# A change to a kernel

A Trainium2 kernel in raw Bass. Each change is traced through the code before it is run; then its result is given, and at the end why.

## The inputs

From the reference program:

~~~python
kernel_name = 'mk_seq_postln_d1_jaxref_r4_1a4246'
~~~

The reference program's inputs, by name, type and shape:

~~~text
L0_attn_hidden_states: float32 [16, 512, 256]
L0_attn_Wq: float32 [256, 256]
L0_attn_Wk: float32 [256, 256]
L0_attn_Wv: float32 [256, 256]
L0_attn_Wb: float32 [4, 256]
L0_attn_qconv_w: float32 [256, 4]
L0_attn_kconv_w: float32 [256, 4]
L0_attn_vconv_w: float32 [256, 4]
L0_attn_fir_short_w: float32 [4, 64, 3]
L0_attn_fir_long_w: float32 [4, 64, 63]
L0_attn_gate_w1: float32 [512, 288]
L0_attn_gate_b1: float32 [512]
L0_attn_gate_w2: float32 [16, 512]
L0_attn_log_temp: float32 [4]
L0_attn_base_bias: float32 [4, 4]
L0_attn_floor_raw: float32 [4, 4]
L0_attn_onorm_w: float32 [64]
L0_attn_Wo: float32 [256, 256]
L0_ffn_router_w: float32 [256, 8]
L0_ffn_router_b: float32 [8]
L0_ffn_we_gate: float32 [8, 256, 256]
L0_ffn_we_up: float32 [8, 256, 256]
L0_ffn_we_down: float32 [8, 256, 256]
~~~

## The kernel

This version passes the check below. Parts that the changes do not touch are left out, as marked.

~~~python
from contextlib import ExitStack
import concourse.bass as bass
from concourse import mybir
F32 = mybir.dt.float32
F32R = mybir.dt.float32r
BF16 = mybir.dt.bfloat16
U32 = mybir.dt.uint32
I32 = mybir.dt.int32
ALU = mybir.AluOpType
ACT = mybir.ActivationFunctionType
AX = mybir.AxisListType
P = 128
BATCH, SEQ, D = 16, 512, 256
HEADS, DH = 4, 64
TOKENS = BATCH * SEQ
TILES = TOKENS // P
TPB = SEQ // P
CH = D // P
# ... lines 19 to 26 left out
def need(eng, sem, value):
    if isinstance(value, int) and value <= 0:
        return
    eng.wait_ge(sem, value)
def hold(eng, sem, value):
    need(eng, sem, value)
    if not isinstance(value, int):
# ... lines 34 to 41 left out
def conv_and_fir(nc, t):
    G = BATCH * CH
    HALF = P // 2
    TB, RV, NF, XB, LAG = 8, 4, 3, 4, 4
    QUAD = OCT // 2
    OCTETS = D // OCT
    with ExitStack() as ctx:
        def sb(name, shape, dt=F32):
            return ctx.enter_context(nc.sbuf_tensor("A_" + name, shape, dt))
# ... lines 51 to 53 left out
        def sem(name):
            sems.append(nc.alloc_semaphore(name="A_" + name))
            return sems[-1]
# ... lines 57 to 65 left out
        work = sb("work", [P, XB * CH * SEQ + 2 * SEQ + 3 * (HALF + SEQ) + 3 * SEQ])
# ... lines 67 to 69 left out
        place = [0]
        def part(n):
            place[0] += n
            return work[:, place[0] - n:place[0]]
        x_t = part(XB * CH * SEQ).rearrange("p (u c n) -> p u c n", u=XB, c=CH)
# ... lines 75 to 83 left out
        x_in = [sem(f"x_in{i}") for i in range(XB)]
# ... lines 85 to 99 left out
        windows = bass.AP(t["fir_long"].tensor, 0, [[OCT, P], [FPAD * OCT, OCTETS], [1, HALF * OCT]])
# ... lines 101 to 104 left out
        def turned_range(n):
            s, m = n // CH, n % CH
            return slice(m * P, (m + 1) * P), slice(s * TPB, (s + 1) * TPB)
        with nc.Block() as block:
            @block.sync
            def _(sp):
# ... lines 111 to 114 left out
                for s in range(BATCH + LAG):
                    if s < BATCH:
                        need(sp, projected, CH * (s - XB + 1))
                        sp.dma_start(x_t[:, s % XB], xd[:, :, s * SEQ:(s + 1) * SEQ]).then_inc(x_in[s % XB], 16)
                    q = s - LAG
                    if q >= 0:
                        rows = slice(q * TPB, (q + 1) * TPB)
# ... lines 122 to 135 left out
            def _(pool):
# ... lines 137 to 146 left out
                def short_middle(n):
# ... lines 148 to 150 left out
                    pool.tensor_tensor(mid, v_t[:, u, HALF:HALF + SEQ - 1],
                                       fw[:, n % CH, 1:2].to_broadcast([P, SEQ - 1]), ALU.mult).then_inc(sh_prod, 1)
# ... lines 153 to 168 left out
            def _(pe):
                pe.wait_ge(weights_in, 48)
                pe.wait_ge(pool_ok, 3)
                def project(n):
                    s, m = n // CH, n % CH
                    pe.wait_ge(x_in[s % XB], 16 * (s // XB + 1))
                    need(pe, taps, 3 * (n - 1))
                    for c in range(CH):
                        mm = nc.tensor.matmul(ps_x[n % 2][:], wv[:, c, m * P:(m + 1) * P],
                                              x_t[:, s % XB, c, :], start=c == 0, stop=c == CH - 1)
# ... lines 179 to 273 left out
            def _(dve):
                dve.wait_ge(weights_in, 48)
                def rest_taps(n):
                    dve.wait_ge(tap3, n + 1)
                    for k in range(1, TAPS):
                        need(dve, taps, 3 * n + k - 1)
                        nc.vector.scalar_tensor_tensor(
                            conv[:, n % 2, k:], ps_x[n % 2][:, :SEQ - k], cw[:, n % CH, 3 - k:4 - k],
                            conv[:, n % 2, k:], ALU.mult, ALU.add).then_inc(taps, 1)
                def short_middle(n):
                    u = n % 3
                    dve.wait_ge(sh_start, n + 1)
                    nc.vector.scalar_tensor_tensor(
                        sh_t[:, u, 1:], v_t[:, u, HALF:HALF + SEQ - 1], fw[:, n % CH, 1:2], sh_t[:, u, 1:],
                        ALU.mult, ALU.add).then_inc(sh_own, 1)
                def short_last(n):
# ... lines 290 to 295 left out
                    nc.vector.scalar_tensor_tensor(
                        sh_t[:, u, 2:], v_t[:, u, HALF:HALF + SEQ - 2], fw[:, n % CH, 0:1], sh_t[:, u, 2:],
                        ALU.mult, ALU.add).then_inc(sh_ready, 1)
# ... lines 299 to 320 left out
NEXP, TOPK = 8, 2
# ... lines 322 to 330 left out
ROW = D + 8
TOK2, SECOND, LEAN = D, D + 1, D + 2
def dispatch(pool, t, x1, slot_u, done):
    for b in range(2):
        for j in range(TPB):
            for k in range(TOPK):
                c = (b * TPB + j) * TOPK + k
                pool.indirect_dma_start(t["xs_d"][:, :], bass.IndirectOffsetOnAxis(ap=slot_u[:, c:c + 1], axis=0),
                                        x1[:, b, j, :], None).then_inc(done, 16)
def delta_and_gate(nc, t, keep):
    with ExitStack() as ctx:
        def sb(name, shape, dt=F32):
            return ctx.enter_context(nc.sbuf_tensor("B_" + name, shape, dt))
        def ps(name, shape=(P, 512)):
            return ctx.enter_context(nc.psum_tensor("B_ps_" + name, list(shape), F32))
        def sem(name):
            return ctx.enter_context(nc.semaphore("B_" + name))
# ... lines 348 to 355 left out
        before = sb("before", [P, P], BF16); ones = sb("ones", [P, P], BF16)
# ... lines 357 to 380 left out
        rl = sb("rl", [P, PT, NEXP]); mx8 = sb("mx8", [P, PT, 8]); mi8 = sb("mi8", [P, PT, 8], U32)
# ... lines 382 to 396 left out
        sl_in = [sem(f"short_long_in{i}") for i in range(2)]; x_in = [sem(f"x_in{i}") for i in range(2)]
# ... lines 398 to 431 left out
        def hp(h):
            return slice((h % 2) * DH, (h % 2 + 1) * DH)
        with nc.Block() as block:
            @block.sync
            def _(sp):
# ... lines 437 to 449 left out
                def load_xa(p):
                    hold(sp, beta_mm, p)
                    hold(sp, projected, 8 * p)
                    sp.dma_start(xa[:], xd[:, :, bass.ds(p * PTOK, PTOK)]).then_inc(xa_in, 16)
                by_half = t["long_d"].rearrange("h j (a t c) -> h j a t c", a=2, c=DH)
                def load_paths(i):
                    hold(sp, o_turned, 4 * i)
                    for b in range(2):
                        r = bass.ds(i * PT + b * TPB, TPB)
# ... lines 459 to 463 left out
                def load_x1(i):
                    hold(sp, scattered, 16 * PT * TOPK * i)
                    hold(sp, x1_out, 32 * i)
                    for b in range(2):
                        r = bass.ds(i * PT + b * TPB, TPB)
                        sp.dma_start(x1[:, b, :, 0:D], tok("x")[:, r, :]).then_inc(x_in[b], 16)
                def load_xg(i, b):
# ... lines 471 to 475 left out
                    sp.dma_start(xg[b], xd[:, :, bass.ds(i * PTOK + b * SEQ, SEQ)]).then_inc(xg_in[b], 16)
                def load_v(i):
                    hold(sp, mixd, 4 * i)
                    sp.dma_start(v_tok[:], tok("v_d")[:, bass.ds(i * PT, PT), :]).then_inc(v_in, 16)
                def solve_dmas(p):
                    for k in a_kept:
                        hold(sp, k, 4 * (p + 1))
                    for k in range(NBLK):
                        s = slice(k * BLK, (k + 1) * BLK)
# ... lines 485 to 488 left out
                def solved_dmas(p):
# ... lines 490 to 495 left out
                    for k in (1, 3):
                        s = slice(k * BLK, (k + 1) * BLK)
                        sp.dma_start(mt[s, :, s], t["scr_xt"][s].rearrange("u k i -> k u i")).then_inc(mt_in[0], 16)
                def store_x1(i):
                    hold(sp, x1_ok, i + 1)
                    for b in range(2):
                        sp.dma_start(tok("x1_d")[:, bass.ds(i * PT + b * TPB, TPB), :], x1[:, b, :, 0:D]).then_inc(x1_out, 16)
# ... lines 503 to 508 left out
                def step(i, has_prev, has_next, has_after):
                    load_xg(i, 0)
                    if has_prev:
                        store_x1(i - 1)
                    load_xg(i, 1)
                    if has_next:
                        solve_dmas(i + 1)
                    if has_after:
                        load_xa(i + 2)
                    if has_next:
                        solved_dmas(i + 1)
                    if has_next:
                        load_v(i + 1)
                    load_x1(i)
                    if has_next:
                        load_paths(i + 1)
                step(0, False, True, True)
                with sp.Fori(1, PAIRS - 2) as i:
                    step(i, True, True, True)
                step(PAIRS - 2, True, True, False)
                step(PAIRS - 1, True, False, False)
# ... lines 530 to 536 left out
            def _(pool):
# ... lines 538 to 561 left out
                def fill_blocks(p):
# ... lines 563 to 565 left out
                    for k in range(FILLS - 1):
                        half = BLK >> (k + 1)
                        above = bass.AP(whole.tensor, whole.offset + half,
                                        [whole.ap[0], [2 * half * (BLK + 1), 1 << k], [BLK, half], [1, half]])
                        pool.memset(above, 0.0).then_inc(masked, 1)
                    diagonal = bass.AP(whole.tensor, whole.offset, [whole.ap[0], [BLK + 1, BLK]])
# ... lines 572 to 579 left out
                def scatter(i):
                    pool.wait_ge(rt, RT * (i + 1))
                    pool.wait_ge(leaned, i + 1)
                    pool.nop(nofuse=True)
                    dispatch(pool, t, x1, slot_u, scattered)
# ... lines 585 to 590 left out
                def step(i, has_prev, has_next):
                    if has_next:
                        fill_blocks(i + 1)
                    if has_prev:
                        scatter(i - 1)
                    if has_next:
                        mask_at(i + 1)
                step(0, False, True)
                with pool.Fori(1, PAIRS - 1) as i:
                    step(i, True, True)
                step(PAIRS - 1, True, False)
                pool.wait_ge(scattered, 16 * PT * TOPK * (PAIRS - 1))
            @block.tensor
            def _(pe):
# ... lines 605 to 631 left out
                def betas(p):
                    need(pe, beta_ok, 2 * p)
                    need(pe, rn_ok, 2 * p)
                    if not isinstance(p, int) or p > 1:
# ... lines 636 to 648 left out
                def turn_k(p, j):
                    b, m = j // CH, j % CH
                    for q in range(TPB):
                        s = slice((b * TPB + q) * P, (b * TPB + q + 1) * P)
# ... lines 653 to 655 left out
                def a_products(p, jj):
                    for c in range(4):
                        s = slice((2 * jj + c // 2) * P, (2 * jj + c // 2 + 1) * P)
# ... lines 659 to 663 left out
                def at_products(p, jj):
                    for c in range(4):
                        s = slice((2 * jj + c // 2) * P, (2 * jj + c // 2 + 1) * P)
# ... lines 667 to 721 left out
                def merges(i, has_next):
# ... lines 723 to 741 left out
                    for bank, u0 in ((B4, 0), (B5, 16)):
                        for u in range(u0, u0 + 16):
                            for q in range(2):
                                s = slice(q * 64, q * 64 + 32)
# ... lines 746 to 782 left out
                def from_state(i, s):
                    pe.wait_ge(r_s, 6 * i + 2 * s)
                    for c in range(4):
                        b, m = c // 2, c % 2
                        tl = slice((b * TPB + s) * P, (b * TPB + s + 1) * P)
# ... lines 788 to 790 left out
                    for c in range(4):
                        b, m = c // 2, c % 2
                        tl = slice((b * TPB + s) * P, (b * TPB + s + 1) * P)
# ... lines 794 to 919 left out
                def rank(i):
                    pe.wait_ge(rt, RT * i + 7)
                    pe.wait_ge(rn_ok, 2 * min(i + 3, PAIRS) if isinstance(i, int) else 2 * (i + 3))
# ... lines 923 to 943 left out
                def step(i, has_prev, has_next):
                    if has_next:
                        hold(pe, x_out, 16 * (i + 1))
                        project(i + 1, 0)
                    merges(i, has_next)
                    pe.wait_ge(m_dve, 9 * (i + 1))
                    solve_rows(i, 0)
                    pe.wait_ge(m_act, 9 * (i + 1))
                    if has_prev:
                        turn_mix(i - 1)
                    recur(i, has_prev, has_next)
                    if has_next:
                        stage1b(i + 1, i - 1 if has_prev else None)
                    else:
                        router(i - 1)
                        turn_routes(i - 1)
                        rank(i - 1)
                    for b in range(2):
                        gate(i, b, has_prev, has_next)
                    if has_next:
                        at_first(i + 1)
                    for b in range(2):
                        turn_logits(i, b, has_prev, has_next)
                    if has_next:
                        at_rest(i + 1)
                step(0, False, True)
                with pe.Fori(1, PAIRS - 1) as i:
                    step(i, True, True)
                step(PAIRS - 1, True, False)
# ... lines 973 to 982 left out
            def _(act):
# ... lines 984 to 1020 left out
                def keep_routes(i):
                    act.wait_ge(rt_mm, i + 1)
                    act.wait_ge(beta_turned, min(i + 3, PAIRS) if isinstance(i, int) else i + 3)
# ... lines 1024 to 1064 left out
                def merge(i, k):
# ... lines 1066 to 1070 left out
                    if k == 0:
                        for q in range(2):
                            s = slice(q * 64, q * 64 + 32)
                            cp(z1[s, 16:32, :], c(B3[s, :]))
                    elif k == 1:
                        for q in range(2):
                            s = slice(q * 64, q * 64 + 32)
# ... lines 1078 to 1121 left out
                def lean(i):
                    act.wait_ge(rt, RT * i + 5)
                    A(x1[:].rearrange("p b t c -> p (b t) c")[:, :, LEAN], lead[:], ACT.Tanh, scale=0.5).then_inc(leaned, 1)
                def gate(i, b, has_prev):
# ... lines 1126 to 1130 left out
                    for c in range(HID_CH):
                        act.wait_ge(gate_mm, 4 * half + c + 1)
                        A(hid[:, c, :], X[c % 2][:], ACT.Gelu, bias=b1[:, c:c + 1]).then_inc(gelu_ok, 1)
                        if has_prev and b == 0 and c == 1:
                            lean(i - 1)
# ... lines 1136 to 1146 left out
                def load_solved(p):
                    hold(act, x_out, 16 * (p + 1))
                    for k in (0, 2, 1):
                        s = slice(k * BLK, (k + 1) * BLK)
# ... lines 1151 to 1153 left out
                    for k in (0, 2):
                        s = slice(k * BLK, (k + 1) * BLK)
# ... lines 1156 to 1210 left out
                def step(i, has_prev, has_next, has_after):
                    recur(i, has_prev, has_next)
                    if has_next:
                        stage1b(i + 1, i - 1 if has_prev else None)
                    else:
                        keep_routes(i - 1)
                    for b in range(2):
                        gate(i, b, has_prev)
                    if has_next:
                        keep_at(i + 1)
                    merge_and_mix(i, has_next, has_after)
                step(0, False, True, True)
                with act.Fori(1, PAIRS - 2) as i:
                    step(i, True, True, True)
                step(PAIRS - 2, True, True, False)
                step(PAIRS - 1, True, False, False)
# ... lines 1227 to 1232 left out
                lean(PAIRS - 1)
            @block.vector
            def _(dve):
# ... lines 1236 to 1239 left out
                V.tensor_scalar(wo[:], wo[:], onw[:, 0:1], None, ALU.mult).then_inc(dve_c, 1)
# ... lines 1241 to 1244 left out
                V.tensor_scalar(base8[:], iota8[:], float(CAP), None, ALU.mult).then_inc(dve_c, 1)
                dve.wait_ge(act_c, 3)
                V.tensor_scalar(floor16[:], floor16[:], 0.05, None, ALU.mult).then_inc(dve_c, 1)
# ... lines 1248 to 1251 left out
                low = slice(2 * STATS, 3 * STATS)
# ... lines 1253 to 1256 left out
                def taps_of(p, g):
                    gg = g % 4
                    dve.wait_ge(tap3, 8 * p + g + 1)
                    for k in range(1, TAPS):
                        need(dve, taps, 24 * p + 3 * g + k - 1)
                        V.scalar_tensor_tensor(conv[:, g % 2, k:], X[g % 2][:, :SEQ - k],
                                               cw[:, g // 4, gg % CH, 3 - k:4 - k], conv[:, g % 2, k:],
                                               ALU.mult, ALU.add).then_inc(taps, 1)
# ... lines 1265 to 1269 left out
                def keep_k(p, j):
# ... lines 1271 to 1273 left out
                    V.tensor_tensor(
                        k_tok[:, b * TPB:(b + 1) * TPB, m * P:(m + 1) * P].rearrange("p t (h d) -> p t h d", d=DH),
                        (TR, B2)[j % 2][:].rearrange("p (t h d) -> p t h d", h=2, d=DH),
                        rk_.unsqueeze(3).to_broadcast([P, TPB, 2, DH]), ALU.mult).then_inc(k_kept, 1)
                def stage1b(p, last=None, first=False):
# ... lines 1279 to 1284 left out
                    V.tensor_scalar(beta[:], tanh, 0.5, 0.5, ALU.mult, ALU.add).then_inc(beta_ok, 1)
                    V.tensor_scalar(nbeta[:], tanh, -0.5, -0.5, ALU.mult, ALU.add).then_inc(beta_ok, 1)
# ... lines 1287 to 1291 left out
                    def keep_even(jj):
                        ts = slice(2 * jj, 2 * jj + 2)
                        dve.wait_ge(a_mm, 8 * p + 2 * jj + 1)
                        V.tensor_tensor(a_sb[:, ts, 0::2, :],
                                        (B2, B4)[jj % 2][:].rearrange("p (t m s) -> p t m s", t=2, m=2),
                                        nbeta[:, ts, 0::2].unsqueeze(3).to_broadcast([P, 2, 2, P]),
                                        ALU.mult).then_inc(a_kept[0], 1)
# ... lines 1299 to 1311 left out
                    if last is not None:
                        place(last)
                def solver(p):
# ... lines 1315 to 1318 left out
                    for j in range(1, BLK - 1):
                        left = BLK - 1 - j
                        need(dve, solve, k)
                        V.tensor_tensor(zt[:, 0:left, 0:j], z[:, j + 1:, j:j + 1].to_broadcast([P, left, j]),
                                        z[:, j:j + 1, 0:j].to_broadcast([P, left, j]), ALU.mult).then_inc(solve, 1)
# ... lines 1324 to 1329 left out
                def merge(i, k):
# ... lines 1331 to 1335 left out
                    if k == 0:
                        for q in range(2):
                            s = slice(q * 64, q * 64 + 32)
                            cp(z1[s, 0:16, :], c(B2[s, :]))
                    elif k == 1:
                        for q in range(2):
                            s = slice(q * 64, q * 64 + 32)
# ... lines 1343 to 1360 left out
                def recur(i, has_prev, has_next):
# ... lines 1362 to 1366 left out
                    def residual(s):
# ... lines 1368 to 1371 left out
                        V.tensor_tensor(r_sb, r_sb, bb[:, :, s, :].unsqueeze(3).to_broadcast([P, 2, HEADS, DH]),
                                        ALU.mult).then_inc(r_r, 1)
                    def state(s):
# ... lines 1375 to 1377 left out
                        for q in range(2):
                            hs = slice(q * DH, (q + 1) * DH)
# ... lines 1380 to 1385 left out
                    def output(s):
                        dve.wait_ge(r_o, 4 * i + s + 1)
                        V.tensor_tensor(dl[:, :, s, :].rearrange("p b (h d) -> p b h d", d=DH),
                                        B4[:].rearrange("p (b h d) -> p b h d", h=HEADS, d=DH),
                                        qn[:, :, s, :].unsqueeze(3).to_broadcast([P, 2, HEADS, DH]),
                                        ALU.mult).then_inc(r_out, 1)
# ... lines 1392 to 1445 left out
                def stats(i):
# ... lines 1447 to 1455 left out
                    V.scalar_tensor_tensor(dm[:], dm[:], 0.25, dm[:], ALU.mult, ALU.mult).then_inc(st_dve, 1)
                    V.tensor_scalar(g[:, :, :, 0], g[:, :, :, 0], 0.5, None, ALU.mult).then_inc(st_dve, 1)
                    dve.wait_ge(st_dve, c + 6)
                    V.scalar_tensor_tensor(g[:, :, :, 1], g[:, :, :, 1], 1.0 / DH, dm[:], ALU.mult,
# ... lines 1460 to 1465 left out
                def softmax(i):
# ... lines 1467 to 1474 left out
                    V.tensor_tensor(t4(lg), t4(lg), itemp[:].unsqueeze(1).unsqueeze(3).to_broadcast([P, PT, HEADS, PATHS]),
                                    ALU.mult).then_inc(sm_dve, 1)
# ... lines 1477 to 1485 left out
                    V.tensor_tensor(lg[:], lg[:], r32[:].unsqueeze(2).to_broadcast(g3), ALU.mult).then_inc(sm_dve, 1)
# ... lines 1487 to 1494 left out
                    V.tensor_tensor(lg[:], lg[:], r32[:].unsqueeze(2).to_broadcast(g3), ALU.mult).then_inc(sm_dve, 1)
                v3 = lambda x: x.rearrange("p t (h d) -> p (t h) d", d=DH)
                def weigh(i, b):
# ... lines 1498 to 1500 left out
                    V.tensor_tensor(v3(lo[:, b]), v3(lo[:, b]), p3(1), ALU.mult).then_inc(mix[b], 1)
                    V.tensor_tensor(v3(dlt), v3(dlt), p3(2), ALU.mult).then_inc(mix[b], 1)
                    V.tensor_tensor(v3(sh[:, b]), v3(sh[:, b]), p3(0), ALU.mult).then_inc(mixd, 1)
# ... lines 1504 to 1517 left out
                def scale_mix(i, b):
# ... lines 1519 to 1522 left out
                    V.tensor_tensor(v3(lo[:, b]), v3(lo[:, b]), r.unsqueeze(2).to_broadcast([P, 16, DH]),
                                    ALU.mult).then_inc(mix[b], 1)
                def first_rows(i):
# ... lines 1526 to 1528 left out
                    V.tensor_tensor(r_sb, vv[:, :, 0], bb[:, :, 0, :].unsqueeze(3).to_broadcast([P, 2, HEADS, DH]),
                                    ALU.mult).then_inc(r_r, 1)
# ... lines 1531 to 1555 left out
                def add_out(i, b):
                    dve.wait_ge(x_in[b], 16 * (i + 1))
# ... lines 1558 to 1571 left out
                def scale_norm(i):
# ... lines 1573 to 1575 left out
                    V.scalar_tensor_tensor(shift[:], mv[:, :, 0], -1.0, rstd[:], ALU.mult, ALU.mult).then_inc(ln, 1)
                def choose(i):
# ... lines 1578 to 1597 left out
                    V.tensor_tensor(oh[:], ef[:].unsqueeze(2).to_broadcast([P, PT * TOPK, NEXP]),
                                    iota8[:].unsqueeze(1).to_broadcast([P, PT * TOPK, NEXP]), ALU.is_equal).then_inc(rt, 1)
# ... lines 1600 to 1603 left out
                    V.tensor_copy(xr[:, :, TOK2], tok2[:])
                    V.tensor_copy(xr[:, :, SECOND], ef[:].rearrange("p (t k) -> p t k", k=TOPK)[:, :, 1]).then_inc(carried, 1)
                    dve.wait_ge(carried, 2 * i + 1)
                    V.tensor_scalar(tok2[:], tok2[:], float(2 * PTOK), None, ALU.add).then_inc(carried, 1)
                def place(i):
                    c = RT * i
                    o4 = oh[:].rearrange("p (t k) e -> p t k e", k=TOPK)
                    dve.wait_ge(ranked, i + 1)
                    V.tensor_tensor(rk[:], SM[:, 2 * P:2 * P + PT * NEXP].rearrange("p (t e) -> p t e", e=NEXP),
                                    base8[:].unsqueeze(1).to_broadcast([P, PT, NEXP]), ALU.add).then_inc(rt, 1)
                    dve.wait_ge(rt, c + 8)
                    V.tensor_tensor(o4, o4, rk[:].unsqueeze(2).to_broadcast([P, PT, TOPK, NEXP]), ALU.mult).then_inc(rt, 1)
                    dve.wait_ge(rt, c + 9)
                    V.tensor_reduce(slot_f[:], oh[:], AX.X, ALU.add).then_inc(rt, 1)
                    dve.wait_ge(rt, c + 10)
                    dve.nop(nofuse=True)
                    V.tensor_copy(slot_u[:], slot_f[:]).then_inc(rt, 1)
                    V.tensor_reduce(m_sum[:], m_bf[:].rearrange("p t e -> p e t"), AX.X, ALU.add).then_inc(rt, 1)
                    dve.wait_ge(rt, c + 12)
                    V.tensor_tensor(m_acc[:], m_acc[:], m_sum[:], ALU.add).then_inc(rt, 1)
# ... lines 1624 to 1631 left out
                def step(i, has_prev, has_next, has_after):
                    recur(i, has_prev, has_next)
                    if has_next:
                        stage1b(i + 1, i - 1 if has_prev else None)
                        solver(i + 1)
                    else:
                        choose(i - 1)
                        stats(i)
                        place(i - 1)
                    merge_and_mix(i, has_next, has_after)
                step(0, False, True, True)
                with dve.Fori(1, PAIRS - 2) as i:
                    step(i, True, True, True)
                step(PAIRS - 2, True, True, False)
                step(PAIRS - 1, True, False, False)
# ... lines 1647 to 1652 left out
                place(end)
EXTRA = NEXP
NMOE = TOKENS * TOPK // P + EXTRA
SPARE = NEXP * CAP
GU = 2 * D
def experts_and_combine(nc, t, keep):
    with ExitStack() as ctx:
        def sb(name, shape, dt=F32):
            return ctx.enter_context(nc.sbuf_tensor("C_" + name, shape, dt))
        def ps(name):
            return ctx.enter_context(nc.psum_tensor("C_ps_" + name, [P, 512], F32))
        def sem(name):
            return ctx.enter_context(nc.semaphore("C_" + name))
        m_acc = keep["m_acc"]
        def parts(name, shape):
            return [sb(f"{name}_{x}", shape, F32R) for x in ("high", "low")]
        wide, narrow = NEXP * CH * GU, NEXP * CH * D
        w_parts = parts("w", [P, wide + narrow])
        wgu = [w[:, 0:wide].rearrange("p (e c n) -> p e c n", e=NEXP, c=CH) for w in w_parts]
        wd = [w[:, wide:].rearrange("p (e c n) -> p e c n", e=NEXP, c=CH) for w in w_parts]
        PRODUCTS = ((0, 0), (0, 1), (1, 0))
        WP = 6
        ident = sb("ident", [P, P]); ones = sb("ones", [P, P], BF16); zero = sb("zero", [P, NEXP + EXTRA, ROW]); inowhere = sb("inowhere", [P, NEXP + EXTRA], I32)
        i8 = sb("i8", [P, NEXP], I32); it = sb("it", [P, NMOE], I32); i64 = sb("i64", [P, TILES], I32)
        ip = sb("ip", [P, 1], I32)
        f8 = sb("f8", [P, NEXP]); ft = sb("ft", [P, NMOE]); f64 = sb("f64", [P, TILES]); fp = sb("fp", [P, 1])
        cnt = sb("cnt", [P, NEXP]); gt = sb("gt", [P, NEXP, TILES]); tiles = sb("tiles", [P, NEXP])
        below = sb("below", [P, NEXP, NEXP]); tbase = sb("tbase", [P, NEXP]); tend = sb("tend", [P, NEXP])
# ... lines 1681 to 1689 stand in the diff
        YB = 10
        FRONT = 12
        spent = [w[:].bitcast(F32) for w in w_parts]
        per_part = (wide + narrow) // (G4 * TOPK * D)
        def gx(g):
            if g < FRONT:
                flat = keep["area"][:, g * G4 * D:(g + 1) * G4 * D]
            else:
                at = (YB - per_part) * G4 * TOPK * D + (g - FRONT) * G4 * D
                flat = spent[1][:, at:at + G4 * D]
            return flat.rearrange("p (t c) -> p t c", t=G4)
        def gy(g):
            part, at = divmod(g % YB, per_part)
            return spent[part][:, at * G4 * TOPK * D:(at + 1) * G4 * TOPK * D].rearrange("p (t c) -> p t c", t=G4)
        lbn = sb("lbn", [P, 2, G4, 6]); mv = sb("mv", [P, 2, G4, 2]); rstd = sb("rstd", [P, 2, G4]); shift = sb("shift", [P, 2, G4])
        eps = sb("eps", [P, 1])
        ps_x = [ps(f"x{i}") for i in range(2)]; ps_g = [ps(f"g{i}") for i in range(2)]
        ps_a = [ps(f"a{i}") for i in range(2)]; ps_y = [ps(f"y{i}") for i in range(2)]
        w_in, pool_c, idx, counted = keep["experts_in"], sem("pool_const"), sem("tables"), sem("counted")
        tiles_ok, pads_ok, dest_ok = sem("tiles_ok"), sem("pads_ok"), sem("dest_ok")
        zero_ok, normed, rest = sem("zero_ok"), sem("normed"), sem("last_rows")
        zeroed, spare_ok = sem("pads_zeroed"), sem("spare_zeroed")
        x_in = [sem(f"x_in{i}") for i in range(XB)]; w_high, w_low, x_low, a_low = sem("w_high"), sem("w_low"), sem("x_low"), sem("a_low")
        y_out = [sem(f"y_out{i}") for i in range(2)]
        x_turned, x_kept, gu_mm, silu_ok, act_ok = (sem(n) for n in ("x_turned", "x_kept", "gu_mm", "silu_ok", "act_ok"))
        a_turned, a_kept, y_mm, y_kept = (sem(n) for n in ("a_turned", "a_kept", "y_mm", "y_kept"))
        gy_in = [sem(f"gy_in{i}") for i in range(YB)]; front_in, gx_in = sem("front_in"), [sem(f"gx_in{i}") for i in range(groups - FRONT)]
# ... lines 1717 to 1719 left out
        PL = 4
# ... lines 1721 to 1723 left out
        with nc.Block() as block:
            @block.sync
            def _(sp):
# ... lines 1727 to 1730 left out
                for e in range(NEXP):
                    row = sp.value_load(pad_i[0:1, e:e + 1], min_val=0, max_val=NEXP * CAP - P)
                    sp.dma_start(xs[bass.ds(row, P), :], zero[:, e]).then_inc(zeroed, 16)
                sp.wait_ge(rest, 16 * PT * TOPK)
                sp.wait_ge(tiles_ok, 2)
                sp.wait_ge(zeroed, 16 * NEXP)
                sp.wait_ge(spare_ok, 16 * EXTRA)
                def load(j, q):
                    hold(sp, x_turned, j - XB + 1)
                    hold(sp, placed, PL // 2 * (j - XB) + PL - q % 2 * PL // 2)
                    row = sp.value_load(xrow_i[0:1, bass.ds(j, 1)], min_val=0, max_val=SPARE + (EXTRA - 1) * P)
                    sp.dma_start(xb[:, q], xs[bass.ds(row, P), :]).then_inc(x_in[q], 16)
                for q in range(XB):
                    load(q, q)
                with sp.Fori(1, NMOE // XB) as i:
                    for q in range(XB):
                        load(XB * i + q, q)
                def load_y(g):
                    if g >= YB:
                        sp.wait_ge(fin, FIN * (g - YB) + 2)
                    sp.dma_start(gy(g), ytok[:, g * G4:(g + 1) * G4, :]).then_inc(gy_in[g % YB], 16)
                for u in range(2):
                    sp.wait_ge(y_out[u], 16 * NMOE // 2)
                for g in range(YB):
                    load_y(g)
                for g in range(FRONT, groups):
                    sp.dma_start(gx(g), tok("x1_d")[:, g * G4:(g + 1) * G4, :]).then_inc(gx_in[g - FRONT], 16)
                for g in range(YB, groups):
                    load_y(g)
            @block.gpsimd
            def _(pool):
                pool.iota(i8[:], [[1, NEXP]], base=0, channel_multiplier=0).then_inc(pool_c, 1)
                pool.iota(it[:], [[1, NMOE]], base=0, channel_multiplier=0).then_inc(pool_c, 1)
                pool.iota(i64[:], [[P, TILES]], base=0, channel_multiplier=0).then_inc(pool_c, 1)
                pool.iota(ip[:], [[0, 1]], base=0, channel_multiplier=1).then_inc(pool_c, 1)
                pool.iota(inowhere[:], [[P, NEXP + EXTRA]], base=TOPK * TOKENS, channel_multiplier=1).then_inc(pool_c, 1)
                dispatch(pool, t, keep["x1"], keep["slot_u"], rest)
                pool.memset(ident[:], 0.0).then_inc(pool_c, 1)
# ... lines 1769 to 1782 stand in the diff
            def _(pe):
                mm = nc.tensor.matmul
                pe.wait_ge(zero_ok, 1)
                mm(ps_y[0][:, 0:NEXP], ones[:], m_acc[:], start=True, stop=True).then_inc(counted, 1)
                pe.wait_ge(w_low, WP)
                pe.wait_ge(pool_c, 7)
                pe.wait_ge(tiles_ok, 2)
                def turn_x(j, q):
                    u = q % 2
                    pe.wait_ge(x_in[q], 16 // XB * (j - q) + 16)
                    need(pe, x_low, j - 1)
                    for c in range(CH):
                        w = nc.tensor.transpose(ps_x[u][:, c * P:(c + 1) * P], xb[:, q, c * P:(c + 1) * P], ident[:])
                    w.then_inc(x_turned, 1)
                def experts(j):
                    both = pe.value_load(ex_i[0:1, bass.ds(j, 1)], min_val=0, max_val=NEXP * NEXP - 1)
                    return both % NEXP, both // NEXP
                def products(out, left, right, u, e, done):
                    n_ = 0
                    for c in range(CH):
                        for lp, rp in PRODUCTS:
                            w = mm(out, left[lp][:, u, c, :], right[rp][:, bass.ds(e, 1), c, :], start=n_ == 0,
                                   stop=n_ == CH * len(PRODUCTS) - 1)
                            n_ += 1
                    w.then_inc(done, 1)
                def gate_up(j, u, e):
                    pe.wait_ge(x_low, j + 1)
                    need(pe, act_ok, j - 1)
                    products(ps_g[u][:], xt, wgu, u, e, gu_mm)
                def turn_act(j, u):
                    pe.wait_ge(act_ok, j + 1)
                    need(pe, a_low, j - 1)
                    for c in range(CH):
                        w = nc.tensor.transpose(ps_a[u][:, c * P:(c + 1) * P], av[:, u, c * P:(c + 1) * P], ident[:])
# ... lines 1817 to 1824 left out
                def step(j, q):
                    u = q % 2
                    e, e_down = experts(j)
                    if not isinstance(j, int) or j > 2:
                        down(j - 3, 1 - u, e_down)
                    if not isinstance(j, int) or j + 1 < NMOE:
                        turn_x(j + 1, (q + 1) % XB)
                    if not isinstance(j, int) or j > 1:
                        turn_act(j - 2, u)
                    gate_up(j, u, e)
                for j in range(1, 3 + XB):
                    step(j, j % XB)
                with pe.Fori(1, NMOE // XB - 1) as i:
                    for k in range(XB):
                        step(XB * i + 3 + k, (3 + k) % XB)
                for j in range(NMOE - XB + 3, NMOE):
                    step(j, j % XB)
                for j in range(NMOE - 3, NMOE):
                    if j > NMOE - 3:
# ... lines 1844 to 1846 left out
            def _(act):
                A = nc.scalar.activation
                act.wait_ge(w_in, 16 * 3 * NEXP)
                for k in range(WP):
                    piece = slice(k * (wide + narrow) // WP, (k + 1) * (wide + narrow) // WP)
                    A(w_parts[0][:, piece], keep["area"][:, piece], ACT.Copy).then_inc(w_high, 1)
                def keep_x(j, u):
                    act.wait_ge(x_turned, j + 1)
                    need(act, gu_mm, j - 1)
                    A(xt[0][:, u].rearrange("p c n -> p (c n)"), ps_x[u][:, 0:D], ACT.Copy).then_inc(x_kept, 1)
                def keep_a(j, u):
                    act.wait_ge(a_turned, j + 1)
                    need(act, y_mm, j - 1)
                    A(avt[0][:, u].rearrange("p c n -> p (c n)"), ps_a[u][:, 0:D], ACT.Copy).then_inc(a_kept, 1)
                def silu(j, u):
                    act.wait_ge(gu_mm, j + 1)
                    need(act, act_ok, j - 1)
                    A(sg[:, u], ps_g[u][:, 0:D], ACT.Silu).then_inc(silu_ok, 1)
                def keep_y(j, u, q):
                    act.wait_ge(y_mm, j + 1)
                    if not isinstance(j, int) or j > 1:
                        act.wait_ge(y_out[u], 8 * (j - u))
                    act.wait_ge(placed, PL // 2 * (j - q % 2) + PL)
                    A(yb[:, u], ps_y[u][:, 0:D], ACT.Copy, scale=share[:, q:q + 1]).then_inc(y_kept, 1)
                def step(j, q):
                    u = q % 2
                    if not isinstance(j, int) or j + 1 < NMOE:
                        keep_x(j + 1, 1 - u)
                    if not isinstance(j, int) or j > 1:
# ... lines 1876 to 1900 stand in the diff
                def norm(g):
                    act.wait_ge(scaled, 2 * (g + 1))
                    for j in range(G4):
                        w = A(gx(g)[:, j], gx(g)[:, j], ACT.Identity, bias=shift[:, g % 2, j:j + 1],
                              scale=rstd[:, g % 2, j:j + 1])
                    w.then_inc(normed, 1)
                def store(g):
                    act.wait_ge(normed, g + 1)
                    act.dma_start(tok("out")[:, g * G4:(g + 1) * G4, :], gx(g)).then_inc(out_ok, 16)
                for g in range(groups):
                    root(g)
                    if g:
                        norm(g - 1)
                        store(g - 1)
                norm(groups - 1)
                store(groups - 1)
                act.wait_ge(out_ok, 16 * groups)
            @block.vector
            def _(dve):
                V = nc.vector
                count = [0]
                def then(ins):
                    ins.then_inc(idx, 1)
                    count[0] += 1
# ... lines 1925 to 1936 left out
                V.tensor_copy(zero[:, :, TOK2], inowhere[:]).then_inc(zero_ok, 1)
                V.memset(zero[:, :, SECOND:SECOND + 1], -1.0).then_inc(zero_ok, 1)
                dve.wait_ge(counted, 1)
                then(V.tensor_copy(cnt[:], ps_y[0][:, 0:NEXP]))
                then(V.scalar_tensor_tensor(pad[:], f8[:], float(CAP), cnt[:], ALU.mult, ALU.add))
# ... lines 1942 to 1947 left out
                then(V.tensor_tensor(below[:], below[:], bc(tiles[:], 1, s), ALU.mult))
                then(V.tensor_reduce(tbase[:], below[:], AX.X, ALU.add))
                then(V.tensor_tensor(tend[:], tbase[:], tiles[:], ALU.add))
                s = [P, NMOE, NEXP]
                then(V.tensor_tensor(ge[:], bc(ft[:], 2, s), bc(tend[:], 1, s), ALU.is_ge))
                then(V.tensor_reduce(ex[:], ge[:], AX.X, ALU.add))
                then(V.tensor_scalar(exc[:], ex[:], float(NEXP - 1), None, ALU.min))
                then(V.tensor_copy(exb[:, 0:3], exc[:, 0:3]))
                then(V.scalar_tensor_tensor(exb[:, 3:NMOE], exc[:, 0:NMOE - 3], float(NEXP), exc[:, 3:NMOE], ALU.mult, ALU.add))
                V.tensor_copy(ex_i[:], exb[:]).then_inc(tiles_ok, 1)
                then(V.tensor_tensor(ge[:], ge[:], bc(tiles[:], 1, s), ALU.mult))
                then(V.tensor_reduce(tb[:], ge[:], AX.X, ALU.add))
                then(V.tensor_tensor(tb[:], ft[:], tb[:], ALU.subtract))
                then(V.tensor_scalar(xrow[:], ex[:], float(CAP), None, ALU.mult))
                V.scalar_tensor_tensor(xrow_i[:], tb[:], float(P), xrow[:], ALU.mult, ALU.add).then_inc(tiles_ok, 1)
                def gated(j, u):
                    dve.wait_ge(silu_ok, j + 1)
                    need(dve, a_turned, j - 1)
                    V.tensor_tensor(av[:, u], sg[:, u], ps_g[u][:, D:GU], ALU.mult).then_inc(act_ok, 1)
                def low_x(j, u):
                    dve.wait_ge(x_kept, j + 1)
                    need(dve, gu_mm, j - 1)
                    flat = lambda x: x[:, u].rearrange("p c n -> p (c n)")
                    V.tensor_tensor(flat(xt[1]), ps_x[u][:, 0:D], flat(xt[0]), ALU.subtract).then_inc(x_low, 1)
                def low_a(j, u):
                    dve.wait_ge(a_kept, j + 1)
# ... lines 1974 to 1995 stand in the diff
                    V.tensor_tensor(w_parts[1][:, piece], keep["area"][:, piece], w_parts[0][:, piece],
                                    ALU.subtract).then_inc(w_low, 1)
                low_x(0, 0)
                low_x(1, 1)
                gated(0, 0)
                def step(j, k):
                    if not isinstance(j, int) or j + 1 < NMOE:
                        low_x(j + 1, (k + 1) % 2)
# ... lines 2004 to 2011 stand in the diff
                    for k in range(XB):
# ... lines 2013 to 2019 stand in the diff
                    c, u = FIN * g, g % 2
                    if g < FRONT:
                        dve.wait_ge(front_in, 16 * FRONT)
                    else:
                        dve.wait_ge(gx_in[g - FRONT], 16)
                    dve.wait_ge(gy_in[g % YB], 16 * (g // YB + 1))
                    for k in range(TOPK):
                        if k:
                            dve.wait_ge(fin, c + 1)
                        V.tensor_tensor(gx(g), gx(g), gy(g)[:, :, k * D:(k + 1) * D], ALU.add).then_inc(fin, 1)
                    dve.wait_ge(fin, c + 2)
                    for j in range(G4):
                        V.bn_stats(lbn[:, u, j], gx(g)[:, j]).then_inc(fin, 1)
                    need(dve, normed, g - 1)
                    for j in range(G4):
                        dve.wait_ge(fin, c + 2 + j + 1)
                        V.bn_aggr(mv[:, u, j], lbn[:, u, j]).then_inc(fin, 1)
                def combined(g):
                    u = g % 2
                    dve.wait_ge(rooted, g + 1)
                    V.reciprocal(rstd[:, u], rstd[:, u]).then_inc(scaled, 1)
                    dve.wait_ge(scaled, 2 * g + 1)
                    V.scalar_tensor_tensor(shift[:, u], mv[:, u, :, 0], -1.0, rstd[:, u], ALU.mult, ALU.mult).then_inc(scaled, 1)
# ... lines 2043 to 2047 left out
def post_norm_layer(nc, t):
    t = dict(t)
    for name, shape in (
        ("v_d", (TOKENS, D)), ("short_d", (TOKENS, D)), ("long_d", (HEADS, P // 2, 2 * TILES * DH)), ("x1_d", (TOKENS, D)),
        ("scr_a", (NBLK, BLK, UNITS, BLK)), ("scr_x", (P, BLK, BLK)), ("scr_xt", (P, BLK, BLK)),
        ("xs_d", (SPARE + EXTRA * P, ROW)), ("y_d", (TOPK * TOKENS + (NEXP + EXTRA) * P, D)),
# ... lines 2054 to 2056 left out
    with ExitStack() as ctx:
        def sb(name, shape, dt=F32):
            return ctx.enter_context(nc.sbuf_tensor(name, shape, dt))
# ... lines 2060 to 2062 left out
        keep = {
            "area": area, "wgu": wgu, "wg": wgu[:, :, :, 0:D], "wu": wgu[:, :, :, D:GU], "wd": wd,
            "experts_in": ctx.enter_context(nc.semaphore("experts_in")),
            "x1": sb("x1", [P, 2, TPB, ROW]), "slot_u": sb("slot_u", [P, PT * TOPK], U32),
# ... lines 2067 to 2105 left out
~~~

## The check

Each version is built for the chip and then run in the instruction-level simulator with its race detector on. The run must end, and the outputs must be finite and agree with the reference within bounds. A version can fail by a data race, a semaphore race, a deadlock, NaN or inf, wrong values, a read of memory that it has not written, or a refusal by the build. The simulator fills memory that was never written with NaN and refuses most reads of bytes that still belong to an earlier tile.

## Change 1, to the kernel above

~~~diff
--- before.py
+++ after.py
@@ -1681,9 +1681,9 @@
         ge = sb("ge", [P, NMOE, NEXP]); ex = sb("ex", [P, NMOE]); tb = sb("tb", [P, NMOE])
         xrow = sb("xrow", [P, NMOE]); xrow_i = sb("xrow_i", [P, NMOE], I32); ex_i = sb("ex_i", [P, NMOE], I32); exc = sb("exc", [P, NMOE]); exb = sb("exb", [P, NMOE])
         pad = sb("pad", [P, NEXP]); pad_i = sb("pad_i", [P, NEXP], I32)
-        share = sb("share", [P, 4]); even = sb("even", [P, 4]); other = sb("other", [P, 4])
         XB = 8
-        xb = sb("xb", [P, XB, ROW]); dest = sb("dest", [P, 4], U32); placed = sem("placed"); xt = parts("xt", [P, 2, CH, P]); sg = sb("sg", [P, 2, D]); av = sb("av", [P, 2, D])
+        share = sb("share", [P, XB]); even = sb("even", [P, XB]); other = sb("other", [P, XB])
+        xb = sb("xb", [P, XB, ROW]); dest = sb("dest", [P, XB], U32); placed = sem("placed"); xt = parts("xt", [P, 2, CH, P]); sg = sb("sg", [P, 2, D]); av = sb("av", [P, 2, D])
         avt = parts("avt", [P, 2, CH, P]); yb = sb("yb", [P, 2, D])
         G4 = 4
         groups = TILES // G4
@@ -1769,14 +1769,41 @@
                 pool.wait_ge(pool_c, 6)
                 pool.affine_select(out=ident[:], in_=ident[:], compare_op=ALU.not_equal, fill=1.0, base=0,
                                    pattern=[[-1, P]], channel_multiplier=1).then_inc(pool_c, 1)
+                def place(j, q):
+                    for k in range(2):
+                        pool.wait_ge(x_in[q + k], 16 // XB * (j - q) + 16)
+                    if not isinstance(j, int) or j >= XB:
+                        for u in range(2):
+                            pool.wait_ge(y_out[u], 8 * (j - q % 2) + 16 - 8 * XB)
+                    two, lean = slice(q, q + 2), xb[:, q:q + 2, LEAN]
+                    n = j // 2 * PL if isinstance(j, int) else j * (PL // 2)
+                    pool.tensor_tensor(other[:, two], xb[:, q:q + 2, SECOND], ex[:, bass.ds(j, 2)], ALU.is_equal).then_inc(placed, 1)
+                    pool.tensor_scalar(even[:, two], lean, -0.5, 0.5, ALU.mult, ALU.add).then_inc(placed, 1)
+                    pool.wait_ge(placed, n + 2)
+                    pool.tensor_tensor(dest[:, two], other[:, two], xb[:, q:q + 2, TOK2], ALU.add).then_inc(dest_ok, 2)
+                    pool.tensor_tensor(other[:, two], other[:, two], lean, ALU.mult).then_inc(placed, 1)
+                    pool.wait_ge(placed, n + 3)
+                    pool.tensor_tensor(share[:, two], even[:, two], other[:, two], ALU.add).then_inc(placed, 1)
                 def scatter(j, u, q):
                     hold(pool, dest_ok, j + 1)
                     hold(pool, y_kept, j + 1)
                     pool.indirect_dma_start(t["y_d"][:, :], bass.IndirectOffsetOnAxis(ap=dest[:, q:q + 1], axis=0),
                                             yb[:, u], None).then_inc(y_out[u], 16)
-                with pool.Fori(0, NMOE // 4) as i:
-                    for q in range(4):
-                        scatter(4 * i + q, q % 2, q)
+                def pair(j, q):
+                    if not isinstance(j, int) or j + 4 < NMOE:
+                        place(j + 4, (q + 4) % XB)
+                    for k in range(2):
+                        scatter(j + k, k, q + k)
+                pool.wait_ge(tiles_ok, 2)
+                place(0, 0)
+                place(2, 2)
+                for j in range(0, XB, 2):
+                    pair(j, j)
+                with pool.Fori(1, NMOE // XB - 1) as i:
+                    for q in range(0, XB, 2):
+                        pair(XB * i + q, q)
+                for j in range(NMOE - XB, NMOE, 2):
+                    pair(j, j % XB)
                 for u in range(2):
                     pool.wait_ge(y_out[u], 16 * NMOE // 2)
             @block.tensor
@@ -1876,25 +1903,27 @@
                         keep_a(j - 2, u)
                     silu(j, u)
                     if not isinstance(j, int) or j > 1:
-                        keep_y(j - 2, u, (q + 2) % 4)
+                        keep_y(j - 2, u, (q + XB - 2) % XB)
                 keep_x(0, 0)
                 keep_x(1, 1)
                 silu(0, 0)
                 for j in range(1, 4):
-                    step(j, j % 4)
+                    step(j, j)
                 act.wait_ge(w_low, WP)
                 for g in range(FRONT):
                     act.dma_start(gx(g), tok("x1_d")[:, g * G4:(g + 1) * G4, :]).then_inc(front_in, 16)
-                    step(2 * g + 4, 2 * g % 4)
-                    step(2 * g + 5, (2 * g + 1) % 4)
-                with act.Fori(FRONT // 2 + 1, NMOE // 4 - 1) as i:
-                    for q in range(4):
-                        step(4 * i + q, q)
-                for j in range(NMOE - 4, NMOE):
-                    step(j, j % 4)
+                    for j in (2 * g + 4, 2 * g + 5):
+                        step(j, j % XB)
+                for j in range(2 * FRONT + 4, 4 * XB):
+                    step(j, j % XB)
+                with act.Fori(4, NMOE // XB - 1) as i:
+                    for q in range(XB):
+                        step(XB * i + q, q)
+                for j in range(NMOE - XB, NMOE):
+                    step(j, j % XB)
                 for j in (NMOE - 2, NMOE - 1):
                     keep_a(j, j % 2)
-                    keep_y(j, j % 2, j % 4)
+                    keep_y(j, j % 2, j % XB)
                 def root(g):
                     act.wait_ge(fin, FIN * (g + 1))
                     A(rstd[:, g % 2], mv[:, g % 2, :, 1], ACT.Sqrt, bias=eps[:, 0:1]).then_inc(rooted, 1)
@@ -1974,22 +2003,6 @@
                     need(dve, y_mm, j - 1)
                     flat = lambda x: x[:, u].rearrange("p c n -> p (c n)")
                     V.tensor_tensor(flat(avt[1]), ps_a[u][:, 0:D], flat(avt[0]), ALU.subtract).then_inc(a_low, 1)
-                def place(j, q):
-                    d = q % 4
-                    dve.wait_ge(x_in[q], 16 // XB * (j - q) + 16)
-                    dve.wait_ge(x_in[q + 1], 16 // XB * (j - q) + 16)
-                    if not isinstance(j, int) or j > 3:
-                        for u in range(2):
-                            dve.wait_ge(y_out[u], 8 * (j - d % 2) - 16)
-                    two, lean = slice(d, d + 2), xb[:, q:q + 2, LEAN]
-                    n = j // 2 * PL if isinstance(j, int) else j * (PL // 2)
-                    V.tensor_tensor(other[:, two], xb[:, q:q + 2, SECOND], ex[:, bass.ds(j, 2)], ALU.is_equal).then_inc(placed, 1)
-                    V.tensor_scalar(even[:, two], lean, -0.5, 0.5, ALU.mult, ALU.add).then_inc(placed, 1)
-                    dve.wait_ge(placed, n + 2)
-                    V.tensor_tensor(dest[:, two], other[:, two], xb[:, q:q + 2, TOK2], ALU.add).then_inc(dest_ok, 2)
-                    V.tensor_tensor(other[:, two], other[:, two], lean, ALU.mult).then_inc(placed, 1)
-                    dve.wait_ge(placed, n + 3)
-                    V.tensor_tensor(share[:, two], even[:, two], other[:, two], ALU.add).then_inc(placed, 1)
                 for k in range(WP):
                     piece = slice(k * (wide + narrow) // WP, (k + 1) * (wide + narrow) // WP)
                     dve.wait_ge(w_high, k + 1)
@@ -2004,8 +2017,6 @@
                     if not isinstance(j, int) or j > 1:
                         low_a(j - 2, k % 2)
                     gated(j, k % 2)
-                    if k % 2 == 0:
-                        place(j - 2, (k + XB - 2) % XB)
                 for j in range(1, 3 + XB):
                     step(j, j % XB)
                 with dve.Fori(1, NMOE // XB - 1) as i:
@@ -2013,7 +2024,6 @@
                         step(XB * i + 3 + k, (3 + k) % XB)
                 for j in range(NMOE - XB + 3, NMOE):
                     step(j, j % XB)
-                place(NMOE - 2, XB - 2)
                 for j in (NMOE - 2, NMOE - 1):
                     low_a(j, j % 2)
                 def combine(g):
~~~

### Trace

1. The hunks, in order.
   - Allocation: `share`, `even`, `other`, `dest` widen from 4 to `XB` = 8 columns, and `XB = 8` moves above their use.
   - gpsimd: `place` arrives here. It touches `x_in`, `y_out`, `placed`, `dest_ok`, `xb`, `ex`, `other`, `even`, `dest` and `share`. `pair` runs `place(j + 4)` before two scatters, and there is a new `tiles_ok` wait.
   - scalar: `keep_y` gets a slot modulo 8, and the loop is split as 1..3, 4..27, 28..31, Fori, tail.
   - vector: `place` and its three call sites go.

2. Space and names. Four tensors grow by 16 bytes per partition each, 64 bytes in all, so no sum is needed. `XB` is defined before `share`. `ex` is the C-phase tensor in the enclosing scope, and `place` in the gpsimd block clashes with nothing printed.

3. Trip counts. TOKENS = 8192, so NMOE = 128 + 8 = 136 and NMOE // XB = 17.
   - Pool: `range(0, XB, 2)` gives pairs 0..6, `Fori(1, 16)` gives tiles 8..127, and the tail gives 128..134. Every tile scatters once.
   - Places: 0 and 2 come first, then j + 4 from each pair. Pair 6 places 10; i = 1 places 12, 14, 16, 18; i = 15, q = 6 places 130; pairs 128 and 130 place 132 and 134; pairs 132 and 134 place none. All 68 pairs are covered once, in order.
   - `ex[:, bass.ds(j, 2)]` at j = 134 ends at 136, the tensor's width.

4. Slots. `(q + 4) % XB` for j = 8i + 4 + 4 gives slot 0, which matches tile 8i + 8. For q = 0 it gives slot 4, matching 8i + 4. The x_in wait is 2*(j - q) + 16: tile 4 waits 16, tile 8 (slot 0) waits 32, tile 134 (slot 6) waits 272 = 17 loads. Slot q + 1 uses the same number, correct for its odd tile.

5. Can x_in be met by a later load? The next load of slot q holds on `placed` at 2*(j-8) + 4 - (q%2)*2. For tile 8 that is 4, for tile 9 also 4, both after place(0) has made its four increments. The reload is issued only after this wait has passed, so two loads never share a slot's count.

6. Does `placed` also cover the read of `xb[..., TOK2]` by the `dest` instruction, which increments only `dest_ok`? That instruction stands before the last two that increment `placed`. The GPSIMD page in the Trainium skill says each core takes its share of instruction N+1 only after finishing its share of N, and completion needs all eight cores. Completion of `share` therefore implies each core has finished `dest`. The reload is ordered.

7. Hazards inside `place` on Pool. `wait_ge(placed, n + 2)` stands before the read of `other` by `dest`. The multiply itself reads `other[:, two]` and overwrites it in place after `dest` read it, on the same partitions. `wait_ge(placed, n + 3)` covers `share` reading `other`, and `even` was covered by n + 2. n = 2j: place(0) uses 2, 3 and ends at 4; place(134) ends at 272. Partitions never cross cores here, apart from the DMA's use of `dest`, and `hold(pool, dest_ok, j + 1)` guards that: the pair before leaves j, this pair makes j + 2.

8. Is `ex` complete when Pool first reads it? Vector reduces it, then `exc` and `xrow` read it, and `xrow_i` makes the second `tiles_ok`. The full body of `then` is left out, but `xrow_i` consumes `xrow`, itself made from `ex`. `pool.wait_ge(tiles_ok, 2)` precedes place(0), and no printed line writes `ex` again. PE and SP trust the same count.

9. Reuse of `dest` and `share`. place(j) waits y_out[u] >= 8j + 16 - 64 = 8j - 48. For j = 8 that is 16, i.e. scatter of tiles 0 and 1; for j = 10 it is 32; for j = 134 it is 1024 = 64 scatters, tiles up to 126 and 127. These are exactly the last users of the slots. `share[:, q]` of tile j - 8 was read by `keep_y`, whose `y_kept` that scatter held on, so it is ordered too.

10. The DMA page in the Trainium skill warns that two DMAs in flight on one semaphore can satisfy a wait meant for the first. Are two scatters of one u in flight? scatter(j) needs `y_kept` j + 1, and `keep_y(j)` waits y_out[u] >= 8*(j - u), i.e. every scatter through j - 2. So at most one is in flight per u. When pair(j) reaches place(j + 4), it asks for 8j - 16, tiles through j - 3. Tile j - 2 was issued only after that value was complete. The wait is exact, and also free of delay.

11. Deadlock. Pool pair(j) needs loads j + 4 and j + 5. Load j + 5 needs x_turned j - 2 and the placing of pair j - 4, both behind pair(j). `turn_x` of those tiles needs no scatter at or after j. `keep_y(j)` needs pair j placed (done at pair j - 4) and scatter j - 2 (issued at pair j - 2). PE's `down(j)` comes in its step j + 3, needing x up to tile j + 3; load j + 3 needs pair j - 6 placed. No edge returns to Pool's later work. At start, place(0) and place(2) need loads 0..3, which wait only on dispatch, tables and zeroing; all dispatches are issued before. `tiles_ok` hangs on `counted`, which comes before PE's `pool_c` wait.

12. Scalar loop. step(1..3) use q = j; the FRONT loop does 4..27; then 28..31; Fori(4, 16) does 32..127; then 128..135. `keep_y(j - 2, u, (q + 6) % 8)`: j = 2 gives 0, j = 32 gives 6 for tile 30, j = 135 gives 5 for tile 133; the end uses 6 and 7. Placed waits: tile 0 waits 4, tile 1 waits 4, tile 30 waits 64, tile 135 waits 272. The front loads still follow `w_low`.

13. Removed waits on Vector. DVE no longer waits x_in, y_out or placed. `low_x` waits `x_kept`, `gated` waits `silu_ok` and `a_turned`, `low_a` waits `a_kept` and `y_mm`: none leaned on the removed ones. In the tail, `gy` over `spent` is loaded by SP after all y_out, and `combine` waits `gy_in`.

14. Operand legality. All operands of the moved instructions are SBUF; none is PSUM. They are tensor_tensor and tensor_scalar, no scalar_tensor_tensor. The `dest` output is U32 from fp32 integers below 2^24, exact. The Trainium skill does not say whether Pool takes `is_equal` or this cast; of memory spaces it rules out only PSUM. The int form of `hold` on Pool reaches `wait_ge`; its left-out tail applies only to register values.

15. Weighing. No ordering or index fault was found. The riskiest new access is Pool rewriting `dest[:, two]` while a scatter may read it; `pool.wait_ge(y_out[u], 8 * (j - q % 2) + 16 - 8 * XB)` closes it, made exact by the wait in `keep_y`. The remaining doubt is a build refusal of a Pool operand form. The forecast is a pass.

Verdict before the run: it passes the check (chance of passing: 80 in 100).

### Result

The version was refused by the build.

~~~text
AssertionError: tensor_tensor on nc.gpsimd: is_equal with in0 dt.float32, in1 dt.float32 and out dt.float32 has no Pool-engine datapath: with a floating-point out the Pool engine runs only pow, or add, subtract and mult on floating-point inputs (neuron-cc: NCC_IBIR766 "the Pool engine only supports pow/add/subtract/mult for float TensorTensor", or NCC_IXCG966 / NCC_IXCG083 when in0 is a 32- or 64-bit integer); use nc.vector.tensor_tensor
  line 2080, in post_norm_layer: experts_and_combine(nc, t, keep)
  line 1760, in experts_and_combine: @block.gpsimd
  line 1798, in _: place(0, 0)
  line 1780, in place: pool.tensor_tensor(other[:, two], xb[:, q:q + 2, SECOND], ex[:, bass.ds(j, 2)], ALU.is_equal).then_inc(placed, 1)
~~~

## Trying a fix

The build refuses `pool.tensor_tensor(other[:, two], xb[:, q:q + 2, SECOND], ex[:, bass.ds(j, 2)], ALU.is_equal)`. For a float32 `out` the message allows a Pool tensor_tensor only pow, or add, subtract and mult on float inputs. The change moved `place` from Vector to gpsimd and kept this comparison. Step 14 of the trace left open whether Pool takes `is_equal`, and step 15 kept that doubt. The repair must supply the same 0 or 1 in `other` on Pool. Subtracting `ex` from the small whole numbers in SECOND is exact, and a following tensor_scalar can compare the difference with 0.0. The extra dependent instruction needs its own count, so `PL` becomes 6, an even number that `PL // 2` divides properly. Keeping the comparison on Vector would also answer the message, but would put the wait for x rows back there.

~~~diff
--- before.py
+++ after.py
@@ -1718,5 +1718,5 @@
         out_ok = sem("out")
         FIN = 2 + 2 * G4
-        PL = 4
+        PL = 6
         xs = t["xs_d"]
         ytok = t["y_d"][0:TOPK * TOKENS].rearrange("(t p k) c -> p t (k c)", p=P, k=TOPK)
@@ -1778,11 +1778,13 @@
                     two, lean = slice(q, q + 2), xb[:, q:q + 2, LEAN]
                     n = j // 2 * PL if isinstance(j, int) else j * (PL // 2)
-                    pool.tensor_tensor(other[:, two], xb[:, q:q + 2, SECOND], ex[:, bass.ds(j, 2)], ALU.is_equal).then_inc(placed, 1)
+                    pool.tensor_tensor(other[:, two], xb[:, q:q + 2, SECOND], ex[:, bass.ds(j, 2)], ALU.subtract).then_inc(placed, 1)
                     pool.tensor_scalar(even[:, two], lean, -0.5, 0.5, ALU.mult, ALU.add).then_inc(placed, 1)
                     pool.wait_ge(placed, n + 2)
+                    pool.tensor_scalar(other[:, two], other[:, two], 0.0, None, ALU.is_equal).then_inc(placed, 1)
+                    pool.wait_ge(placed, n + 3)
                     pool.tensor_tensor(dest[:, two], other[:, two], xb[:, q:q + 2, TOK2], ALU.add).then_inc(dest_ok, 2)
                     pool.tensor_tensor(other[:, two], other[:, two], lean, ALU.mult).then_inc(placed, 1)
-                    pool.wait_ge(placed, n + 3)
-                    pool.tensor_tensor(share[:, two], even[:, two], other[:, two], ALU.add).then_inc(placed, 1)
+                    pool.wait_ge(placed, n + 4)
+                    pool.tensor_tensor(share[:, two], even[:, two], other[:, two], ALU.add).then_inc(placed, 2)
                 def scatter(j, u, q):
                     hold(pool, dest_ok, j + 1)
~~~

Subtract is on the message's list, and the comparison becomes a tensor_scalar against an immediate. Each place now adds 1 + 1 + 1 + 1 + 2 = 6 to `placed`, matching `PL`, and the waits in `load`, `keep_y` and `n` scale with it. The risks are a refusal of `is_equal` in a Pool tensor_scalar, a refusal of the U32 output of the `dest` add that the first fault hid, or an unprinted use of the old count. A pass is more likely than not. Chance of passing: 72 in 100.

The patched version was refused by the build.

~~~text
AssertionError: tensor_tensor on nc.gpsimd: an integer add needs in0, in1 and out of one dtype, got dt.float32, dt.float32 and dt.uint32 (neuron-cc: NCC_EBIR028 "Integer TensorTensor operation add requires matching dtypes for all operands"); convert first, or use nc.vector.tensor_tensor
  line 2082, in post_norm_layer: experts_and_combine(nc, t, keep)
  line 1760, in experts_and_combine: @block.gpsimd
  line 1800, in _: place(0, 0)
  line 1785, in place: pool.tensor_tensor(dest[:, two], other[:, two], xb[:, q:q + 2, TOK2], ALU.add).then_inc(dest_ok, 2)
~~~

### A second try, on top of the first

The run shows that the first fault is gone: the build accepted the subtract and the tensor_scalar comparison, and now refuses a fault they hid. The new message names `pool.tensor_tensor(dest[:, two], other[:, two], xb[:, q:q + 2, TOK2], ALU.add)`: `other` and `xb` are float32 while `dest` is U32, and an integer add on Pool needs one dtype for all three operands. The change brought the line over from Vector as it stood. The repair can add in float32 and then convert. `share[:, two]` is float32 and free at that point, because the `y_out` waits have passed and its final value comes last. It can hold the sum until a tensor_copy converts it into `dest`. The sum needs its own count before the copy, and the copy must finish before `share` is overwritten.

~~~diff
--- before.py
+++ after.py
@@ -1783,8 +1783,11 @@
                     pool.tensor_scalar(other[:, two], other[:, two], 0.0, None, ALU.is_equal).then_inc(placed, 1)
                     pool.wait_ge(placed, n + 3)
-                    pool.tensor_tensor(dest[:, two], other[:, two], xb[:, q:q + 2, TOK2], ALU.add).then_inc(dest_ok, 2)
+                    pool.tensor_tensor(share[:, two], other[:, two], xb[:, q:q + 2, TOK2], ALU.add).then_inc(placed, 1)
+                    pool.wait_ge(placed, n + 4)
+                    pool.tensor_copy(dest[:, two], share[:, two]).then_inc(dest_ok, 2)
                     pool.tensor_tensor(other[:, two], other[:, two], lean, ALU.mult).then_inc(placed, 1)
-                    pool.wait_ge(placed, n + 4)
-                    pool.tensor_tensor(share[:, two], even[:, two], other[:, two], ALU.add).then_inc(placed, 2)
+                    pool.wait_ge(placed, n + 5)
+                    pool.wait_ge(dest_ok, j + 2)
+                    pool.tensor_tensor(share[:, two], even[:, two], other[:, two], ALU.add).then_inc(placed, 1)
                 def scatter(j, u, q):
                     hold(pool, dest_ok, j + 1)
~~~

The add is now all float32, and a one-input copy makes the U32 value exactly. `placed` gains 1 six times per place, so `PL` stays 6, and `dest_ok` reaches j + 2 in place(j), before `share` gets its final value. No memory is added. The remaining risks are a refusal of the converting copy on Pool and an unprinted line that depends on the old `PL`. They weigh less than the chance of a pass. Chance of passing: 82 in 100.

The patched version passed the check.

The pass confirms that Pool accepts the float subtract, the tensor_scalar `is_equal` and the converting tensor_copy, and that a `PL` of 6 fits the waits; it was not run on a chip. The patch cures both refusals and keeps `place` on gpsimd with its eight columns. It costs two extra instructions and three extra waits per pair. Whether `pool.wait_ge(dest_ok, j + 2)` is needed was not tested alone.

## Why change 1 failed

The first rule comes from the build: a Pool tensor_tensor with float output has no datapath for a compare, while its multiply and add on floats are allowed. The second is separate: an integer add there needs matching dtypes for both inputs and the output, so it cannot also convert. No semaphore value or slot number plays a part. Before the change these lines ran on Vector, which the build accepts for both forms.

On a chip. The build refuses this version, so no program exists and nothing reaches a chip.

The trace in hindsight. Step 14 went wrong. It let the operands pass on memory and dtype, and left both the compare and the U32 conversion unsettled; the runs showed a refusal in each. Step 15 named a build refusal as the remaining doubt but still forecast a pass.

The printed code gave a hint. The removed lines were on `V`, and `choose` also makes its `is_equal` compare on `V`. In the printed passing code the one gpsimd `tensor_tensor`, in `short_middle`, uses `ALU.mult`. `affine_select` with `ALU.not_equal` is a different instruction. The hint shows only that the forms were untried there; the rules appear in the messages.

Step 1 also miscounts, without bearing on the result: the diff removes two call sites of `place` from vector, `place(j - 2, (k + XB - 2) % XB)` and `place(NMOE - 2, XB - 2)`. The counts of steps 3, 5, 9, 10 and 12 hold. The build stopped before any ordering of this version was run. The patched version has the same loops and the same `x_in` and `y_out` waits, and it passed.

To carry over. When an elementwise instruction moves from the vector engine to gpsimd, check its form, its ALU operation and all its dtypes together, as well as its memory. By these messages a Pool tensor_tensor with float output takes only pow, or add, subtract and mult on float inputs, and an integer add needs one dtype throughout. A subtract followed by a tensor_scalar compare, and a float add followed by a tensor_copy, keep the work on gpsimd.
